# A change to a kernel

A Trainium2 kernel in raw Bass. Each change is traced through the code before it is run; then its result is given, and at the end why.

## The inputs

From the reference program:

~~~python
kernel_name = 'mk_hybrid_d1_jaxref_r8_02cb15'
~~~

The reference program's inputs, by name, type and shape:

~~~text
L0_attn_a_x: float32 [2, 1024, 256]
L0_attn_a_w_qkv: float32 [256, 288]
L0_attn_a_b_qkv: float32 [288]
L0_attn_a_w_fc: float32 [256, 256]
L0_attn_a_b_fc: float32 [256]
L0_attn_b_Wq: float32 [256, 256]
L0_attn_b_Wk: float32 [256, 256]
L0_attn_b_Wv: float32 [256, 256]
L0_attn_b_Wo: float32 [256, 256]
L0_ffn_w12: float32 [8, 256, 256]
L0_ffn_w3: float32 [8, 256, 128]
L0_ffn_router_w: float32 [8, 256]
L0_ffn_expert_bias: float32 [8]
L0_ffn_sw1: float32 [1024, 256]
L0_ffn_sw2: float32 [1024, 256]
L0_ffn_sw3: float32 [256, 1024]
~~~

## The kernel

This version passes the check below. Parts that the changes do not touch are left out, as marked.

~~~python
from contextlib import ExitStack
import numpy as np
import concourse.bass as bass
from concourse import mybir
F32 = mybir.dt.float32
F32R = mybir.dt.float32r
BF16 = mybir.dt.bfloat16
U16 = mybir.dt.uint16
U32 = mybir.dt.uint32
ACT = mybir.ActivationFunctionType
ALU = mybir.AluOpType
AX = mybir.AxisListType
NB, N, E = 2, 1024, 256
H, D = 16, 16
P = 128
T = NB * N
TT = T // P
CH = 512
NCH = T // CH
TC = CH // P
KE = E // P
G = H // 4
STEPS = NB * G
QT = N // P
HALF = QT // 2
NEXP = 8
UNITS = 16
FS = UNITS * NCH
EPS = 1e-5
NEG = -1e30
ROWS = 96
ALIBI = 6
PRODUCTS = [(0, 0), (1, 0), (2, 0), (0, 1), (1, 1), (0, 2)]
RUNS = [(0, 3), (3, 5), (5, 6)]
SBANKS = 3
KM_BANKS = (0, 1, 2)
SU_BANKS = (3, 6, 7)
def score_units():
    units = []
    for qt in range(QT):
        if qt >= HALF:
            units += [(qt, 0, j, 1, CH, False) for j in range(4)]
        width = P * (qt % HALF + 1)
        share = min(4, CH // width)
        units += [(qt, qt // HALF, j, share, width, True) for j in range(0, 4, share)]
    return units
SU = score_units()
NSU = len(SU) + 1
QUADS = [(kt, part) for kt in range(QT) for part in range(kt // HALF, 2)]
PIECES = 4 * len(QUADS)
LAST_QUAD = (QUADS.index((HALF - 1, 0)), QUADS.index((QT - 1, 1)))
def queries(q):
    kt, part = QUADS[q]
    return max(CH * part, P * kt), CH * (part + 1)
def last_quad(S, q):
    kt, part = QUADS[q]
    same = [n for n, (k, a) in enumerate(QUADS) if a == part and k % 2 == kt % 2]
    at = same.index(q)
    n = len(QUADS) * S + same[at - 1] - (len(QUADS) if at == 0 else 0)
    return n if n >= 0 else None
# ... lines 61 to 74 left out
FC_BEHIND = {10 + 3 * t: t for t in range(QT)}
PV_LAG = 2
PV_BEHIND = 1
INVERT_AT, DIVIDE_AT = (3, 21), (14, 34)
QKV = [[("kv", 0), ("q", 0), ("q", 1)],
       [("q", 0), ("q", 1), ("k", 0), ("k", 1), ("v", 0), ("v", 1)]]
SPLIT = [3, 4]
STATS_AT = (5, 7)
PBUFS = 6
def qkv_index(l, c, m):
    return (l and NCH * len(QKV[0])) + len(QKV[l]) * c + m
def split_index(l, c, m):
    return (l and NCH * SPLIT[0]) + SPLIT[l] * c + m
def turns(l, s):
    return (l and len(range(s % SBANKS, STEPS, SBANKS))), s // SBANKS + 1
def wait(eng, sem, count):
    if not isinstance(count, int) or count > 0:
        eng.wait_ge(sem, count)
def split_product(pe, out, terms):
    for n, (lh, ll, rh, rl) in enumerate(terms):
        pe.matmul(out, lh, rh, start=n == 0, stop=False)
        pe.matmul(out, ll, rh, start=False, stop=False)
        last = pe.matmul(out, lh, rl, start=False, stop=n == len(terms) - 1)
    return last
def program(nc, x, w_a, b_a, fc_a, b_fc, w_b, fc_b, w_units, router, ebias, iota, consts, slopes, krows, out):
    x_v = x.rearrange("b (t p) e -> p (b t) e", p=P)
    out_v = out.rearrange("b (t p) e -> p (b t) e", p=P)
    w_a_v = w_a.rearrange("(k p) m -> p k m", p=P)
    w_b_v = w_b.rearrange("(k p) m -> p k m", p=P)
    router_v = router.rearrange("(k p) m -> p k m", p=P)
    q_parts = [nc.dram_tensor(f"q_parts{l}", (NB, 3, D, H, N), BF16).ap() for l in range(2)]
    inverses = nc.dram_tensor("inverses", (2 * STEPS, 2, 4, CH), F32).ap()
    k_parts = [nc.dram_tensor(f"k_parts{l}", (NB, 3, D, (1, H)[l], N), BF16).ap() for l in range(2)]
    with ExitStack() as ctx:
        def sb(name, shape, dt):
            return ctx.enter_context(nc.sbuf_tensor(name, shape, dt))
        def sem(name):
            return ctx.enter_context(nc.semaphore(name))
        xs = sb("xs", [P, TT, E], F32)
        st = sb("st", [P, TT, 6], F32)
        mv = sb("mv", [P, TT, 2], F32)
        ve = sb("ve", [P, TT], F32)
        rstd = sb("rstd", [P, TT], F32)
        zero = sb("zero", [P, 1], F32)
        mhalf = sb("mhalf", [P, TC], F32)
        cst = sb("cst", [P, 3, P], F32)
        ident = cst[:, 0, :]
        cstb = sb("cstb", [P, 3, P], BF16)
        identb, mask_q, mask_k = cstb[:, 0, :], cstb[:, 1, :], cstb[:, 2, :]
        bias_a = sb("bias_a", [P, 3], F32)
        wraw = sb("wraw", [P, KE, 768], F32)
        wp_h, wp_l = (sb(f"wp_{n}", [P, KE, 768], F32R) for n in "hl")
        wfc = sb("wfc", [P, G // 2, E], F32)
        bias_fc = sb("bias_fc", [P, E], F32)
        rt_h, rt_l = (sb(f"rt_{n}", [P, KE, P], F32R) for n in "hl")
        vp = sb("vp", [P, TT, H, 32], F32)
        ebb = sb("ebb", [P, NEXP], F32)
        iota8 = sb("iota8", [P, NEXP], F32)
        comb = sb("comb", [P, TT, UNITS], F32)
        mc = sb("mc", [P, 2, 4, QT], F32)
        mab = sb("mab", [P, 2, 2, 4, HALF], F32)
        nmx = sb("nmx", [32, 2, 3, P], BF16)
        nmr = sb("nmr", [32, P], F32)
        xn = sb("xn", [P, 2, TC, E], F32)
        ou = sb("ou", [P, N], F32)
        sums = sb("sums", [32, 2, 2, CH // 8], F32)
        kb = 1024
        size = [32 * kb, 32 * kb, 48 * kb]
        base = [((nc.sbuf_base + 63) // 64) * 64]
        for n in size:
            base.append(base[-1] + n)
        ctx.enter_context(nc.sbuf_tensor("arena", [P, base[-1] - nc.sbuf_base], mybir.dt.uint8))
        def region(r, plan):
            at, found = base[r], []
            for name, shape, dt in plan:
                found.append(nc.alloc_sbuf_tensor_at(name, shape, dt, offset=at))
                at += int(np.prod(shape[1:])) * (2 if dt == BF16 else 4)
            assert at <= base[r] + size[r], (name, at - base[r])
            return found
        (pt,) = region(0, [("pt", [P, 2, 4, N], F32)])
        xt_h, xt_l = region(0, [(f"xt_{n}", [P, KE, T], F32R) for n in "hl"])
        ot, inv = region(1, [("ot", [P, G // 2, T], F32), ("inv", [P, 2, N], F32)])
        yb, yr, hml = region(1, [("yb", [P, 2, CH], F32), ("yr", [P, 2, CH], F32), ("hml", [P, PBUFS, 3, CH], BF16)])
        sg8, sc, sel, eq0, eq1, top, idx, idf, ssum = region(1, [
            ("sg8", [NEXP, NCH, CH], F32), ("sc", [P, TT, NEXP], F32), ("sel", [P, TT, NEXP], F32),
            ("eq0", [P, TT, NEXP], F32), ("eq1", [P, TT, NEXP], F32), ("top", [P, TT, 8], F32),
            ("idx", [P, TT, 8], U32), ("idf", [P, TT, 2], F32), ("ssum", [P, 2, TT], F32)])
        qs, ks = region(2, [(f"{n}s", [P, SBANKS, 4, N], BF16) for n in "qk"])
        wr, = region(2, [("wr", [P, 2, 768], F32)])
        wu_h, wu_l = (nc.alloc_sbuf_tensor_at(f"wu_{n}", [P, 2, 768], F32R, offset=base[2] + (6 + 6 * m) * kb)
                      for m, n in enumerate("hl"))
        hf, sg = (nc.alloc_sbuf_tensor_at(n, [P, 2, CH], F32, offset=base[2] + (18 + 4 * m) * kb)
                  for m, n in enumerate(("hf", "sg")))
        hh, hl = (nc.alloc_sbuf_tensor_at(n, [P, 2, CH], F32R, offset=base[2] + (26 + 4 * m) * kb)
                  for m, n in enumerate(("hh", "hl")))
        st_ps = [ctx.enter_context(nc.psum_tensor(f"st_ps{n}", [P, N], F32)) for n in range(2)]
        o_ps = ctx.enter_context(nc.psum_tensor("o_ps", [P, N], F32))
        su_ps = [ctx.enter_context(nc.psum_tensor(f"su_ps{n}", [P, CH], F32)) for n in range(2)]
        bank = [st_ps[0][:, 0:CH], st_ps[0][:, CH:N], st_ps[1][:, 0:CH], st_ps[1][:, CH:N],
                o_ps[:, 0:CH], o_ps[:, CH:N], su_ps[0][:, :], su_ps[1][:, :]]
        x_in = [sem(f"x_in{c}") for c in range(NCH)]
        bias_in, router_in, inv_zeroed, bias_added = (sem(n) for n in ("bias_in", "router_in", "inv_zeroed", "bias_added"))
        const_in, wraw_in, wfc_in, unit_in = sem("const_in"), sem("wraw_in"), sem("wfc_in"), [sem("unit_in0"), sem("unit_in1")]
        const_ready, w_split, unit_split, ones_set = sem("const_ready"), sem("w_split"), sem("unit_split"), sem("ones_set")
        ln_stats, ln_aggr, ln_var, ln_rstd, xn_done = (sem(n) for n in ("ln_stats", "ln_aggr", "ln_var", "ln_rstd", "xn_done"))
        tr_done, xth_done, xtl_done = sem("tr_done"), sem("xth_done"), sem("xtl_done")
        qkv_done, evac_done, vt_done, vc_done = sem("qkv_done"), sem("evac_done"), sem("vt_done"), sem("vc_done")
        high_done, rest_done, mid_done, parts_done = (sem(n) for n in ("high_done", "rest_done", "mid_done", "parts_done"))
        parts_out = [sem(f"parts_out{n}") for n in range(PBUFS)]
        stk_in = [sem(f"stk_in{n}") for n in range(SBANKS)]
        max_in = [sem(f"max_in{n}") for n in range(SBANKS)]
        keys_in = [sem("keys_in0"), sem("keys_in1")]
        su_ready, su_used, mc_done, nm_step, nm_done = (sem(n) for n in ("su_ready", "su_used", "mc_done", "nm_step", "nm_done"))
        st_ready, p_ready, pv_done, ou_done, inv_done, ot_done = (
            sem(n) for n in ("st_ready", "p_ready", "pv_done", "ou_done", "inv_done", "ot_done"))
        odd_done = sem("odd_done")
        sums_in, inv_out, inv_in = sem("sums_in"), sem("inv_out"), sem("inv_in")
        fc_done, fc_added = sem("fc_done"), sem("fc_added")
        rt_done, sig_done, rtt_done, rt_used, rt_step, comb_done = (
            sem(n) for n in ("rt_done", "sig_done", "rtt_done", "rt_used", "rt_step", "comb_done"))
        g_ready, u_ready, silu_done, h_done, hh_done, hl_done, down_done, added = (
            sem(n) for n in ("g_ready", "u_ready", "silu_done", "h_done", "hh_done", "hl_done", "down_done", "added"))
        out_sent = sem("out_sent")
        def step_no(l, s):
            return STEPS * l + s
        def stk_count(l, s):
            before, own = turns(l, s)
            return 16 * (len(RUNS) * before + (len(RUNS), 2 * len(RUNS) + 1)[l] * own)
        def max_count(l, s):
            before, own = turns(l, s)
            return 16 * 3 * (before + own)
        def tr_bank(p, c, k):
            i = KE * c + k
            banks = 2 if p % 2 else 4
            return bank[4 - banks + i % banks], i - banks if i >= banks else None
        def batch_parts_out(l, b, n):
            return 16 * len(range(n, split_index(l, NCH // NB * (b + 1), 0), PBUFS))
        block = ctx.enter_context(nc.Block())
        @block.sync
        def _(sp):
            for c in range(NCH):
                sp.dma_start(xs[:, TC * c:TC * c + TC, :], x_v[:, TC * c:TC * c + TC, :]).then_inc(x_in[c], 16)
                if c == 0:
                    sp.dma_start(cst[:, :, :], consts).then_inc(const_in, 16)
                    sp.dma_start(wraw[:, :, 0:3 * P], w_a_v).then_inc(wraw_in, 16)
                    sp.dma_start(bias_a[:, :], b_a).then_inc(bias_in, 16)
            sp.dma_start(ebb[:, :], ebias.partition_broadcast(P)).then_inc(router_in, 16)
            sp.dma_start(iota8[:, :], iota).then_inc(router_in, 16)
            sp.dma_start(bias_fc[:, :], b_fc.partition_broadcast(P)).then_inc(wfc_in, 16)
            sp.dma_start(wfc[:, :, :], fc_a).then_inc(wfc_in, 16)
            sp.wait_ge(w_split, 2)
            sp.dma_start(wraw[:, :, 0:P], router_v).then_inc(wraw_in, 16)
            def send_parts(l, c):
                for m in range(SPLIT[l]):
                    kind, mt = QKV[l][m]
                    n = split_index(l, c, m)
                    sp.wait_ge(parts_done, n + 1)
                    parts = q_parts if kind == "q" else k_parts
                    b, late = divmod(c, NCH // NB)
                    dst = parts[l][b].rearrange("t d h n -> (d h) t n")
                    rows = D if kind == "kv" else P
                    sp.dma_start(dst[rows * mt:rows * mt + rows, :, CH * late:CH * late + CH],
                                 hml[0:rows, n % PBUFS, :, :]).then_inc(parts_out[n % PBUFS], 16)
            def load_stack(l, s):
                b, g = divmod(s, G)
                r = s % SBANKS
                if s >= SBANKS:
                    sp.wait_ge(st_ready, PIECES * (step_no(l, s - SBANKS) + 1))
                for first, end in RUNS:
                    for stack, parts in ((qs, q_parts), (ks, k_parts))[:1 + l]:
                        if parts is q_parts:
                            src = parts[l][b, 0:end - first, :, 4 * g:4 * g + 4, :]
                        else:
                            pk = PRODUCTS[first][1]
                            src = parts[l][b, pk:pk + 1, :, 4 * g:4 * g + 4, :].to_broadcast([end - first, D, 4, N])
                        sp.dma_start(stack[D * first:D * end, r, :, :], src).then_inc(stk_in[r], 16)
                if l:
                    sp.dma_start(qs[ROWS:ROWS + ALIBI, r, :, :].bitcast(U16),
                                 slopes[:, 4 * g:4 * g + 4, :]).then_inc(stk_in[r], 16)
            def load_key_rows():
                sp.dma_start(ks[ROWS:ROWS + ALIBI + 3, :, :, :].rearrange("p r j n -> p (r j) n").bitcast(U16),
                             krows.unsqueeze(1).to_broadcast([ALIBI + 3, 4 * SBANKS, N])).then_inc(keys_in[0], 16)
            def load_keys(b):
                for first, end in RUNS:
                    pk = PRODUCTS[first][1]
                    sp.dma_start(ks[D * first:D * end, b, 0, :],
                                 k_parts[0][b, pk:pk + 1, :, 0, :].to_broadcast([end - first, D, N])).then_inc(keys_in[b], 16)
                sp.dma_start(ks[ROWS:ROWS + 3, b, 0, :].bitcast(U16), krows[ALIBI:, :]).then_inc(keys_in[b], 16)
            def send_maxima(l, s):
                r, S = s % SBANKS, step_no(l, s)
                sp.wait_ge(nm_done, S + 1)
                for part in range(3):
                    row = ROWS + l * ALIBI + part
                    sp.dma_start(qs[row:row + 1, r, :, :], nmx[:, S % 2, part, :]).then_inc(max_in[r], 16)
            def gather_sums(S, part):
                sp.wait_ge(ou_done, 2 * S + part + 1)
                sp.dma_start(sums[:, 0, part, :], ou[D * (1 - S % 2):P:32, CH * part:CH * part + CH]).then_inc(sums_in, 16)
            def spread_inverses(S, part):
                sp.wait_ge(inv_done, 2 * S + part + 1)
                sp.dma_start(inverses[S, part], sums[:, 1, part, :]).then_inc(inv_out, 16)
                sp.wait_ge(inv_out, 16 * (2 * S + part + 1))
                if S % STEPS == 0 and part == 0:
                    sp.wait_ge(inv_zeroed, S // STEPS + 1)
                for j in range(4):
                    row = 32 * j + D * (S % 2)
                    sp.dma_start(inv[row:row + D, S % 2, CH * part:CH * part + CH],
                                 inverses[S, part, j].partition_broadcast(D)).then_inc(inv_in, 16)
            def attention(l):
                if l:
                    sp.wait_ge(added, TC * FS)
                    load_key_rows()
                for b in range(NB):
                    for c in range(NCH // NB * b, NCH // NB * (b + 1)):
                        send_parts(l, c)
                    for n in range(PBUFS):
                        sp.wait_ge(parts_out[n], batch_parts_out(l, b, n))
                    if l == 0:
                        load_keys(b)
                    if b == 0:
                        load_stack(l, 0)
                    else:
                        for s in range(1, SBANKS):
                            load_stack(l, s)
                if l == 0:
                    sp.wait_ge(w_split, 4)
                    sp.dma_start(wraw[:, :, :], w_b_v).then_inc(wraw_in, 16)
                send_maxima(l, 0)
                for s in range(STEPS):
                    S = step_no(l, s)
                    if s:
                        spread_inverses(S - 1, 0)
                        gather_sums(S - 1, 1)
                    if s >= 1 and s + 2 < STEPS:
                        load_stack(l, s + 2)
                    if s:
                        spread_inverses(S - 1, 1)
                    gather_sums(S, 0)
                    if s + 1 < STEPS:
                        send_maxima(l, s + 1)
                S = step_no(l, STEPS - 1)
                spread_inverses(S, 0)
                sp.wait_ge(st_ready, PIECES * STEPS * (l + 1))
                for u in range(2):
                    sp.dma_start(wr[:, u, :], w_units[u]).then_inc(unit_in[u], 16)
                gather_sums(S, 1)
                spread_inverses(S, 1)
                if l == 0:
                    sp.wait_ge(fc_done, TT // 2)
                    sp.dma_start(wfc[:, :, :], fc_b).then_inc(wfc_in, 16)
            def experts(f):
                with sp.Fori(1, UNITS // 2) as i:
                    for u in range(2):
                        sp.wait_ge(unit_split, 2 * (UNITS * f) + 4 * i + 2 * u - 2)
                        sp.dma_start(wr[:, u, :], w_units[2 * i + u]).then_inc(unit_in[u], 16)
            attention(0)
            experts(0)
            attention(1)
            experts(1)
            for c in range(NCH):
                sp.wait_ge(added, TC * (2 * FS - NCH + c + 1))
                sp.dma_start(out_v[:, TC * c:TC * c + TC, :], xs[:, TC * c:TC * c + TC, :]).then_inc(out_sent, 16)
            sp.wait_ge(out_sent, 16 * NCH)
        @block.gpsimd
        def _(pool):
            pool.memset(mhalf[:, :], -0.5).then_inc(ones_set, 1)
            pool.memset(zero[:, :], 0.0).then_inc(ones_set, 1)
            pool.memset(comb[:, :, :], 1.0).then_inc(ones_set, 1)
            def rstds(p, first=0, end=NCH):
                for c in range(first, end):
                    t = slice(TC * c, TC * c + TC)
                    pool.wait_ge(ln_aggr, TT * p + TC * (c + 1))
                    pool.tensor_scalar(ve[:, t], mv[:, t, 1], EPS, None, ALU.add).then_inc(ln_var, 1)
                    pool.wait_ge(ln_var, NCH * p + c + 1)
                    pool.tensor_tensor(rstd[:, t], ve[:, t], mhalf[:, :], ALU.pow).then_inc(ln_rstd, 1)
            def last_parts(l):
                for y in range(split_index(l, 0, 0), split_index(l, NCH, 0)):
                    pool.wait_ge(mid_done, y + 1)
                    pool.tensor_tensor(hml[:, y % PBUFS, 2, :], yr[:, y % 2, :], hml[:, y % PBUFS, 1, :], ALU.subtract).then_inc(parts_done, 1)
            def zero_inverses(l):
                for n in range(PBUFS):
                    pool.wait_ge(parts_out[n], batch_parts_out(l, NB - 1, n))
                pool.memset(inv[:, :, :], 0.0).then_inc(inv_zeroed, 1)
            def add_bias():
                pool.wait_ge(wfc_in, 32)
                for t in range(TT):
                    pool.wait_ge(xn_done, t + 1)
                    pool.tensor_tensor(xs[:, t, :], xs[:, t, :], bias_fc[:, :], ALU.add).then_inc(bias_added, 1)
            def split_weights(n, hi, lo, m):
                if n:
                    pool.wait_ge(wraw_in, 16 * (n + 1))
                    pool.tensor_copy(hi, wraw[:, :, 0:m]).then_inc(w_split, 1)
                pool.wait_ge(w_split, 2 * n + 1)
                pool.tensor_tensor(lo, wraw[:, :, 0:m], hi.bitcast(F32), ALU.subtract).then_inc(w_split, 1)
            def split_unit(f, u, i):
                n = UNITS * f + 2 * i + u
                pool.wait_ge(unit_in[u], 16 * (UNITS // 2 * f + i + 1))
                if not isinstance(i, int):
                    pool.wait_ge(down_done, 4 * n - 4)
                pool.tensor_tensor(wu_h[:, u, :], wr[:, u, :], zero[:, :].to_broadcast([P, 768]), ALU.subtract).then_inc(unit_split, 1)
                pool.wait_ge(unit_split, 2 * n + 1)
                pool.tensor_tensor(wu_l[:, u, :], wr[:, u, :], wu_h[:, u, :].bitcast(F32), ALU.subtract).then_inc(unit_split, 1)
            def experts(f):
                with pool.Fori(1, UNITS // 2) as i:
                    for u in range(2):
                        split_unit(f, u, i)
            pool.wait_ge(ones_set, 3)
            rstds(0, 0, 1)
            split_weights(0, wp_h[:, :, 0:3 * P], wp_l[:, :, 0:3 * P], 3 * P)
            rstds(0, 1)
            last_parts(0)
            zero_inverses(0)
            split_weights(1, rt_h[:, :, :], rt_l[:, :, :], P)
            pool.wait_ge(qkv_done, NCH * len(QKV[0]))
            split_weights(2, wp_h[:, :, :], wp_l[:, :, :], 768)
            add_bias()
            rstds(1, 0, 2)
            split_unit(0, 0, 0)
            split_unit(0, 1, 0)
            rstds(1, 2)
            experts(0)
            rstds(2)
            last_parts(1)
            zero_inverses(1)
            rstds(3, 0, 2)
            split_unit(1, 0, 0)
            split_unit(1, 1, 0)
            rstds(3, 2)
            experts(1)
        @block.tensor
        def _(pe):
            def transpose_chunk(p, c):
                pe.wait_ge(xn_done, TT * p + TC * (c + 1))
                for k in range(KE):
                    out_b, before = tr_bank(p, c, k)
                    if before is not None:
                        pe.wait_ge(xtl_done, KE * NCH * p + before + 1)
                    for t in range(TC):
                        last = pe.transpose(out_b[:, P * t:P * t + P], xn[:, c % 2, t, P * k:P * k + P], ident)
                    last.then_inc(tr_done, 1)
            def qkv(l):
                transpose_chunk(2 * l, 0)
                transpose_chunk(2 * l, 1)
                pe.wait_ge(w_split, 2 + 4 * l)
                if l:
                    pe.wait_ge(added, TC * FS)
                for c in range(NCH):
                    pe.wait_ge(xtl_done, KE * (NCH * 2 * l + c + 1))
                    tok = slice(CH * c, CH * c + CH)
                    for m, (kind, mt) in enumerate(QKV[l]):
                        n = qkv_index(l, c, m)
                        out_b = bank[4 + n % 4]
                        wait(pe, evac_done, n - 3)
                        if l == 0 and (n - 4) >= 0 and (n - 4) % 3 == 0:
                            pe.wait_ge(vc_done, (n - 4) // 3 + 1)
                        if kind == "v":
                            for t in range(2):
                                tt = TC * c + 2 * mt + t
                                ts = slice(P * tt, P * tt + P)
                                last = split_product(pe, out_b[:, E * t:E * t + E], [
                                    (xt_h[:, k, ts], xt_l[:, k, ts], wp_h[:, k, 2 * E:], wp_l[:, k, 2 * E:]) for k in range(KE)])
                        else:
                            col = P * (m if l == 0 else {"q": 0, "k": 2}[kind] + mt)
                            last = split_product(pe, out_b, [
                                (wp_h[:, k, col:col + P], wp_l[:, k, col:col + P], xt_h[:, k, tok], xt_l[:, k, tok])
                                for k in range(KE)])
                        last.then_inc(qkv_done, 1)
                    if l == 0:
                        n = qkv_index(l, c, 0)
                        pe.wait_ge(evac_done, n + 1)
                        for t in range(TC):
                            last = pe.transpose(bank[4 + n % 4][:, 32 * t:32 * t + 32],
                                                yb[0:32, split_index(l, c, 0) % 2, P * t:P * t + P], ident[0:32, 0:32])
                        last.then_inc(vt_done, 1)
                    if c + 2 < NCH:
                        transpose_chunk(2 * l, c + 2)
            def key_stack(l, s):
                return (lambda j: ks[:, s // G, 0, :]) if l == 0 else (lambda j: ks[:, s % SBANKS, j, :])
            def query_major(l, s, u):
                qt, half, j0, share, width, diagonal = SU[u]
                n = NSU * step_no(l, s) + u
                if u == 0:
                    pe.wait_ge(stk_in[s % SBANKS], stk_count(l, s))
                    if l == 0 and s == G:
                        pe.wait_ge(keys_in[1], 16 * (len(RUNS) + 1))
                out_b = bank[SU_BANKS[n % len(SU_BANKS)]]
                wait(pe, su_used, n - len(SU_BANKS) + 1)
                rows = ROWS + l * ALIBI
                for a in range(share):
                    c0 = a * width
                    last = pe.matmul(out_b[:, c0:c0 + width], qs[0:rows, s % SBANKS, j0 + a, P * qt:P * qt + P],
                                     key_stack(l, s)(j0 + a)[0:rows, CH * half:CH * half + width],
                                     start=True, stop=not diagonal)
                    if diagonal:
                        last = pe.matmul(out_b[:, c0 + width - P:c0 + width], identb, mask_q, start=False, stop=True)
                last.then_inc(su_ready, 1)
            def transpose_maxima(l, s):
                S = step_no(l, s)
                n = NSU * S + NSU - 1
                pe.wait_ge(mc_done, S + 1)
                pe.wait_ge(su_used, n - len(SU_BANKS) + 1)
                pe.transpose(bank[SU_BANKS[n % len(SU_BANKS)]][0:32, 0:P], mc[:, S % 2, :, :].rearrange("p j t -> p (j t)"), ident).then_inc(su_ready, 1)
            def key_major(l, s, q, j):
                n = PIECES * step_no(l, s) + 4 * q + j
                if q == 0 and j == 0:
                    pe.wait_ge(max_in[s % SBANKS], max_count(l, s))
                wait(pe, p_ready, n - len(KM_BANKS) + 1)
                rows = ROWS + l * ALIBI + 3
                kt, part = QUADS[q]
                lo, hi = queries(q)
                diagonal = lo == P * kt
                last = pe.matmul(bank[KM_BANKS[n % len(KM_BANKS)]][:, lo - CH * part:hi - CH * part], key_stack(l, s)(j)[0:rows, P * kt:P * kt + P],
                                 qs[0:rows, s % SBANKS, j, lo:hi], start=True, stop=not diagonal)
                if diagonal:
                    last = pe.matmul(bank[KM_BANKS[n % len(KM_BANKS)]][:, lo - CH * part:lo - CH * part + P], identb, mask_k, start=False, stop=True)
                last.then_inc(st_ready, 1)
            def values(l, s, q):
                S = step_no(l, s)
                b, g = divmod(s, G)
                kt, part = QUADS[q]
                if kt == 0:
                    wait(pe, ou_done, 2 * S - 1 + part)
                pe.wait_ge(p_ready, PIECES * S + 4 * q + 4)
                lo, hi = queries(q)
                for j in range(4):
                    last = pe.matmul(o_ps[32 * j:32 * j + 32, lo:hi], vp[:, QT * b + kt, 4 * g + j if l else 4 * (g % 2), :],
                                     pt[:, kt % 2, j, lo:hi], start=kt == 0,
                                     stop=kt == (QT if part else HALF) - 1)
                last.then_inc(pv_done, 1)
            def attention(l):
                pe.wait_ge(evac_done, qkv_index(l, NCH - 1, len(QKV[l]) - 1) + 1)
                if l == 0:
                    pe.wait_ge(vc_done, NCH)
                pe.wait_ge(keys_in[0], 16 * (len(RUNS) + 1 + l))
                for u in range(NSU - 1):
                    query_major(l, 0, u)
                transpose_maxima(l, 0)
                for ahead, u in UNITS_BEFORE:
                    query_major(l, ahead, u)
                for n in range(PIECES * STEPS):
                    s, piece = divmod(n, PIECES)
                    q, j = divmod(piece, 4)
                    key_major(l, s, q, j)
                    if j == PV_BEHIND and n // 4 >= PV_LAG:
                        values(l, *divmod(n // 4 - PV_LAG, len(QUADS)))
                    for ahead, u in UNITS_BEHIND[n]:
                        if u < len(SU):
                            query_major(l, ahead, u)
                        else:
                            transpose_maxima(l, ahead)
                    if s == STEPS - 1 and piece in FC_BEHIND:
                        output_projection(l, FC_BEHIND[piece])
                for q in range(len(QUADS) - PV_LAG, len(QUADS)):
                    values(l, STEPS - 1, q)
            def output_projection(l, tt):
                n, t = divmod(TT * l + tt, 2)
                if tt == 0:
                    pe.wait_ge(wfc_in, 16 * (l + 2))
                    pe.wait_ge(su_used, NSU * STEPS * (l + 1))
                if tt in (0, QT, QT + HALF):
                    pe.wait_ge(ot_done, 2 * STEPS * l + {0: 2 * G, QT: 2 * STEPS - 1, QT + HALF: 2 * STEPS}[tt])
                if t == 0 and tt >= 4:
                    pe.wait_ge(fc_added, n - 1)
                for i in range(G // 2):
                    last = pe.matmul(bank[6 + n % 2][:, E * t:E * t + E], ot[:, i, P * tt:P * tt + P], wfc[:, i, :],
                                     start=i == 0, stop=i == G // 2 - 1)
                if t:
                    last.then_inc(fc_done, 1)
            def route(f, c):
                if c == 0:
                    pe.wait_ge(w_split, 4)
                    pe.wait_ge(ou_done, 2 * STEPS * (f + 1))
                if c == 2:
                    pe.wait_ge(fc_added, TT // 2 * (f + 1))
                pe.wait_ge(xtl_done, KE * (NCH * (2 * f + 1) + c + 1))
                tok = slice(CH * c, CH * c + CH)
                split_product(pe, bank[4 + c], [(rt_h[:, k, :], rt_l[:, k, :], xt_h[:, k, tok], xt_l[:, k, tok])
                                                for k in range(KE)]).then_inc(rt_done, 1)
            def transpose_scores(f, c):
                pe.wait_ge(sig_done, NCH * f + c + 1)
                for t in range(TC):
                    last = pe.transpose(bank[4 + c][:, NEXP * t:NEXP * t + NEXP], sg8[:, c, P * t:P * t + P], ident[0:NEXP, 0:NEXP])
                last.then_inc(rtt_done, 1)
            def between(l):
                p = 2 * l + 1
                for c in range(2):
                    transpose_chunk(p, c)
                    output_projection(l, QT + 2 * c)
                    output_projection(l, QT + 2 * c + 1)
                up(l, 0, 0)
                route(l, 0)
                route(l, 1)
                transpose_chunk(p, 2)
                for tt in range(QT + HALF, TT):
                    output_projection(l, tt)
                route(l, 2)
                transpose_chunk(p, 3)
                route(l, 3)
                up(l, 0, 1)
                for c in range(NCH):
                    transpose_scores(l, c)
            def up(f, i, e):
                s = FS * f + 8 * i + e
                u, c = divmod(e, NCH)
                tok = slice(CH * c, CH * c + CH)
                if c == 0:
                    pe.wait_ge(unit_split, 2 * (UNITS * f + 2 * i + u + 1))
                wait(pe, h_done, s - 1)
                for a, ready in enumerate((g_ready, u_ready)):
                    split_product(pe, bank[2 * (e % 2) + a], [
                        (wu_h[:, u, E * a + P * k:E * a + P * k + P], wu_l[:, u, E * a + P * k:E * a + P * k + P],
                         xt_h[:, k, tok], xt_l[:, k, tok]) for k in range(KE)]).then_inc(ready, 1)
            def down(f, i, e):
                s = FS * f + 8 * i + e
                u, c = divmod(e, NCH)
                pe.wait_ge(hl_done, s + 1)
                wait(pe, added, TC * (s - 1))
                for t in range(TC):
                    ts = slice(P * t, P * t + P)
                    last = split_product(pe, bank[4 + 2 * (e % 2) + t // 2][:, E * (t % 2):E * (t % 2) + E], [
                        (hh[:, e % 2, ts], hl[:, e % 2, ts], wu_h[:, u, 2 * E:], wu_l[:, u, 2 * E:])])
                last.then_inc(down_done, 1)
            def experts(f):
                for e in range(8):
                    if e > 1:
                        up(f, 0, e)
                    if e == 0:
                        pe.wait_ge(rt_used, NCH * (f + 1))
                    else:
                        down(f, 0, e - 1)
                with pe.Fori(1, UNITS // 2) as i:
                    for e in range(8):
                        up(f, i, e)
                        if e:
                            down(f, i, e - 1)
                        else:
                            down(f, i - 1, 7)
                down(f, UNITS // 2 - 1, 7)
            pe.wait_ge(const_ready, 3)
            pe.wait_ge(ones_set, 4)
            for l in range(2):
                qkv(l)
                attention(l)
                between(l)
                experts(l)
        @block.scalar
        def _(act):
            def x_hi(p, c):
                for k in range(KE):
                    n = KE * (NCH * p + c) + k
                    act.wait_ge(tr_done, n + 1)
                    act.copy(xt_h[:, k, CH * c:CH * c + CH], tr_bank(p, c, k)[0]).then_inc(xth_done, 1)
            def qkv(l):
                x_hi(2 * l, 0)
                x_hi(2 * l, 1)
                for c in range(NCH):
                    for m, (kind, mt) in enumerate(QKV[l]):
# ... lines 631 to 647 left out
                        wait(act, rest_done, y - 1)
                        if l == 0 and m == 2:
                            act.wait_ge(vt_done, c + 1)
                        act.activation(yb[:, y % 2, :], src, ACT.Identity, **bias).then_inc(evac_done, 1)
                    if c + 2 < NCH:
                        x_hi(2 * l, c + 2)
            def attention(l):
                def take_output(S, part):
                    act.wait_ge(pv_done, len(QUADS) * S + 1 + LAST_QUAD[part])
                    wait(act, ot_done, 2 * S + part - 1)
                    act.copy(ou[:, CH * part:CH * part + CH], o_ps[:, CH * part:CH * part + CH]).then_inc(ou_done, 1)
                for s in range(STEPS):
                    S = step_no(l, s)
                    for n in range(PIECES):
                        q, j = divmod(n, 4)
                        kt, part = QUADS[q]
                        lo, hi = queries(q)
                        i = PIECES * S + n
                        act.wait_ge(st_ready, i + 1)
                        if last_quad(S, q) is not None:
                            act.wait_ge(pv_done, last_quad(S, q) + 1)
                        act.activation(pt[:, kt % 2, j, lo:hi], bank[KM_BANKS[i % len(KM_BANKS)]][:, lo - CH * part:hi - CH * part], ACT.Exp,
                                       scale=1 / np.sqrt(D)).then_inc(p_ready, 1)
                        if s and n == 4 * PV_LAG - 1:
                            take_output(S - 1, 1)
                        if n == 4 * (LAST_QUAD[0] + PV_LAG + 1) - 1:
                            take_output(S, 0)
                take_output(step_no(l, STEPS - 1), 1)
            def route(f, first, end):
                for c in range(first, end):
                    act.wait_ge(rt_done, NCH * f + c + 1)
                    act.activation(sg8[:, c, :], bank[4 + c][0:NEXP, :], ACT.Sigmoid).then_inc(sig_done, 1)
            def hidden(f, i, e):
                s = FS * f + 8 * i + e
                act.wait_ge(g_ready, s + 1)
                wait(act, h_done, s - 1)
                act.activation(sg[:, e % 2, :], bank[2 * (e % 2)], ACT.Silu).then_inc(silu_done, 1)
                act.wait_ge(h_done, s + 1)
                wait(act, down_done, s - 1)
                act.copy(hh[:, e % 2, :], hf[:, e % 2, :]).then_inc(hh_done, 1)
            def experts(f):
                for e in range(8):
                    hidden(f, 0, e)
                with act.Fori(1, UNITS // 2) as i:
                    for e in range(8):
                        hidden(f, i, e)
# ... lines 694 to 703 left out
            for l in range(2):
                qkv(l)
                attention(l)
                for c in range(3):
                    x_hi(2 * l + 1, c)
# ... lines 709 to 713 left out
        def _(dve):
            def stats(p, c):
                if p == 0:
                    dve.wait_ge(x_in[c], 16)
                elif p % 2:
                    dve.wait_ge(fc_added, TT // 2 * (p // 2) + 2 * (c + 1))
                else:
                    dve.wait_ge(added, TC * (FS * (p // 2) - NCH + c + 1))
                for t in range(TC * c, TC * c + TC):
                    dve.bn_stats(st[:, t, :], xs[:, t, :]).then_inc(ln_stats, 1)
                for t in range(TC * c, TC * c + TC):
                    dve.wait_ge(ln_stats, TT * p + t + 1)
                    dve.bn_aggr(mv[:, t, :], st[:, t, :]).then_inc(ln_aggr, 1)
            def normalise(p, c):
                dve.wait_ge(ln_rstd, NCH * p + c + 1)
                wait(dve, tr_done, KE * (NCH * p + c - 1))
                for t in range(TC):
                    tt = TC * c + t
                    dve.tensor_scalar(xn[:, c % 2, t, :], xs[:, tt, :], mv[:, tt, 0:1], rstd[:, tt:tt + 1],
                                      ALU.subtract, ALU.mult).then_inc(xn_done, 1)
            def lows(p, c):
                for k in range(KE):
                    n = KE * (NCH * p + c) + k
                    dve.wait_ge(xth_done, n + 1)
                    dve.tensor_tensor(xt_l[:, k, CH * c:CH * c + CH], tr_bank(p, c, k)[0],
                                      xt_h[:, k, CH * c:CH * c + CH].bitcast(F32), ALU.subtract).then_inc(xtl_done, 1)
            def split(l, c, m):
                y = split_index(l, c, m)
                dve.wait_ge(evac_done, qkv_index(l, c, m) + 1)
                dve.wait_ge(high_done, y + 1)
                wait(dve, parts_done, y - 1)
                dve.tensor_tensor(yr[:, y % 2, :], yb[:, y % 2, :], hml[:, y % PBUFS, 0, :], ALU.subtract).then_inc(rest_done, 1)
                dve.wait_ge(rest_done, y + 1)
                dve.tensor_copy(hml[:, y % PBUFS, 1, :], yr[:, y % 2, :]).then_inc(mid_done, 1)
            def split_chunk(l, c):
                for m in range(SPLIT[l]):
                    split(l, c, m)
                if l == 0:
                    n = qkv_index(l, c, 0)
                    dve.wait_ge(vt_done, c + 1)
                    src = bank[4 + n % 4][:, 0:32 * TC].rearrange("p (t m) -> p t m", m=32)[:, :, D:32]
                    dve.tensor_copy(vp[:, TC * c:TC * c + TC, 0, 0:D], src)
                    dve.tensor_copy(vp[:, TC * c:TC * c + TC, 4, D:32], src).then_inc(vc_done, 1)
# ... lines 757 to 775 left out
            def maximum(l, s, u):
                qt, half, j0, share, width, _ = SU[u]
                S = step_no(l, s)
                n = NSU * S + u
                dve.wait_ge(su_ready, n + 1)
                if qt < HALF:
                    to = mc[:, S % 2, j0:j0 + share, qt]
                else:
                    to = mab[:, S % 2, half, j0:j0 + share, qt - HALF]
                dve.tensor_reduce(to, bank[SU_BANKS[n % len(SU_BANKS)]][:, 0:share * width].rearrange("p (j k) -> p j k", j=share),
                                  AX.X, ALU.max).then_inc(su_used, 1)
            def maxima_parts(l, s):
                S = step_no(l, s)
# ... lines 789 to 801 left out
            def invert(S, part):
                dve.wait_ge(sums_in, 16 * (2 * S + part + 1))
                dve.reciprocal(sums[:, 1, part, :], sums[:, 0, part, :]).then_inc(inv_done, 1)
            def divide(l, s, part):
                b, g = divmod(s, G)
                n0 = N * b + CH * part
                half = slice(CH * part, CH * part + CH)
                dve.wait_ge(inv_in, 64 * (2 * step_no(l, s) + part + 1))
                own = ot[:, g // 2, n0:n0 + CH]
                if g % 2 == 0:
                    dve.tensor_tensor(own, ou[:, half], inv[:, 0, half], ALU.mult).then_inc(ot_done, 1)
                else:
                    n = 2 * (STEPS // 2 * l + s // 2) + part
                    dve.tensor_tensor(ou[:, half], ou[:, half], inv[:, 1, half], ALU.mult).then_inc(odd_done, 1)
                    dve.wait_ge(odd_done, n + 1)
                    dve.tensor_tensor(own, own, ou[:, half], ALU.add).then_inc(ot_done, 1)
            def attention(l):
                for u in range(NSU - 1):
                    maximum(l, 0, u)
                maxima_parts(l, 0)
                for s in range(STEPS):
                    if s + 1 < STEPS:
                        for u in range(NSU - 1):
                            for part in range(2):
                                if s and u == INVERT_AT[part]:
                                    invert(step_no(l, s - 1), part)
                                if s and u == DIVIDE_AT[part]:
                                    divide(l, s - 1, part)
                            maximum(l, s + 1, u)
                        maxima_parts(l, s + 1)
                invert(step_no(l, STEPS - 2), 0)
                divide(l, STEPS - 2, 0)
                invert(step_no(l, STEPS - 2), 1)
            def add_projection(l, q):
                n = TT // 2 * l + q
                dve.wait_ge(fc_done, n + 1)
                if l == 0 and q == 0:
                    dve.wait_ge(bias_added, TT)
                pair = xs[:, 2 * q:2 * q + 2, :].rearrange("p t e -> p (t e)")
                dve.tensor_tensor(pair, bank[6 + n % 2], pair, ALU.add).then_inc(fc_added, 1)
            def between(l):
# ... lines 843 to 851 left out
                normalise(p, 1)
                invert(step_no(l, STEPS - 1), 0)
                divide(l, STEPS - 1, 0)
                lows(p, 0)
                add_projection(l, 4)
                invert(step_no(l, STEPS - 1), 1)
                lows(p, 1)
                add_projection(l, 5)
# ... lines 860 to 872 left out
                def shape(ap):
                    return ap.unsqueeze(2).to_broadcast([P, TT, NEXP])
# ... lines 875 to 908 left out
            def hidden(f, i, e):
                s = FS * f + 8 * i + e
                a = e % 2
                dve.wait_ge(silu_done, s + 1)
                dve.wait_ge(u_ready, s + 1)
                wait(dve, hl_done, s - 1)
                dve.tensor_tensor(hf[:, a, :], bank[2 * a + 1], sg[:, a, :], ALU.mult).then_inc(h_done, 1)
                dve.wait_ge(hh_done, s + 1)
                dve.tensor_tensor(hl[:, a, :], hf[:, a, :], hh[:, a, :].bitcast(F32), ALU.subtract).then_inc(hl_done, 1)
            def add(f, i, e):
                s = FS * f + 8 * i + e
                u, c = divmod(e, NCH)
                dve.wait_ge(down_done, s + 1)
                wait(dve, added, TC * (s - NCH + 1))
                for t in range(TC):
                    tt = TC * c + t
                    col = 2 * i + u
                    dve.scalar_tensor_tensor(xs[:, tt, :], bank[4 + 2 * (e % 2) + t // 2][:, E * (t % 2):E * (t % 2) + E],
                                             comb[:, tt, bass.ds(col, 1)], xs[:, tt, :], ALU.mult, ALU.add).then_inc(added, 1)
            def experts(f):
                for e in range(8):
                    hidden(f, 0, e)
                    if e:
                        add(f, 0, e - 1)
                    route(f, e)
                last = UNITS // 2 - 1
                with dve.Fori(1, last) as i:
                    for e in range(8):
                        hidden(f, i, e)
                        if e:
                            add(f, i, e - 1)
                        else:
                            add(f, i - 1, 7)
                for e in range(8):
                    hidden(f, last, e)
                    add(f, last if e else last - 1, (e - 1) % 8)
                    if f == 0 and e in STATS_AT:
                        stats(2, STATS_AT.index(e))
                if f == 0:
                    normalise(2, 0)
                add(f, UNITS // 2 - 1, 7)
            for l in range(2):
                qkv(l)
                attention(l)
                between(l)
                experts(l)
def parts_of(a):
    found = []
    for _ in range(3):
        bits = a.astype(np.float32).view(np.uint32) & 0xFFFF0000
        found.append((bits >> 16).astype(np.uint16))
        a = a - bits.view(np.float32)
    return found
# ... lines 962 to 977 left out
def kernel(**inputs):
    import concourse.bacc as bacc
    from concourse.bass_utils import run_bass_kernel_spmd
    def get(name):
        return np.asarray(inputs["L0_" + name])
    w_qkv, b_qkv = get("attn_a_w_qkv"), get("attn_a_b_qkv")
    def by_dim(w):
        return w.reshape(-1, H, D).transpose(0, 2, 1).reshape(w.shape)
    w_a = np.concatenate([w_qkv[:, E:], w_qkv[:, :P - 2 * D], by_dim(w_qkv[:, :E])], 1)
    b_a = np.concatenate([b_qkv[E:], b_qkv[:P - 2 * D], by_dim(b_qkv[:E])]).reshape(3, P).T
    def fc_rows(w):
        return w.reshape(G // 2, 2, 4, D, E).transpose(2, 1, 3, 0, 4).reshape(P, G // 2, E)
# ... lines 990 to 993 left out
    def unit_weights(gate, upw, down):
        def rows(w):
            return w.T.reshape(KE, P, P).transpose(1, 0, 2).reshape(P, E)
        return np.concatenate([rows(gate), rows(upw), down.T], 1)
# ... lines 998 to 1008 left out
    args = [nc.dram_tensor(k, v.shape, mybir.dt.from_np(v.dtype), kind="ExternalInput").ap() for k, v in arrays.items()]
    args.append(nc.dram_tensor("out_dram", (NB, N, E), F32, kind="ExternalOutput").ap())
# ... lines 1011 to 1014 left out
~~~

## The check

Each version is built for the chip and then run in the instruction-level simulator with its race detector on. The run must end, and the outputs must be finite and agree with the reference within bounds. A version can fail by a data race, a semaphore race, a deadlock, NaN or inf, wrong values, a read of memory that it has not written, or a refusal by the build. The simulator fills memory that was never written with NaN and refuses most reads of bytes that still belong to an earlier tile.

## Change 1, to the kernel above

~~~diff
--- before.py
+++ after.py
@@ -266,19 +266,6 @@
                 for part in range(3):
                     row = ROWS + l * ALIBI + part
                     sp.dma_start(qs[row:row + 1, r, :, :], nmx[:, S % 2, part, :]).then_inc(max_in[r], 16)
-            def gather_sums(S, part):
-                sp.wait_ge(ou_done, 2 * S + part + 1)
-                sp.dma_start(sums[:, 0, part, :], ou[D * (1 - S % 2):P:32, CH * part:CH * part + CH]).then_inc(sums_in, 16)
-            def spread_inverses(S, part):
-                sp.wait_ge(inv_done, 2 * S + part + 1)
-                sp.dma_start(inverses[S, part], sums[:, 1, part, :]).then_inc(inv_out, 16)
-                sp.wait_ge(inv_out, 16 * (2 * S + part + 1))
-                if S % STEPS == 0 and part == 0:
-                    sp.wait_ge(inv_zeroed, S // STEPS + 1)
-                for j in range(4):
-                    row = 32 * j + D * (S % 2)
-                    sp.dma_start(inv[row:row + D, S % 2, CH * part:CH * part + CH],
-                                 inverses[S, part, j].partition_broadcast(D)).then_inc(inv_in, 16)
             def attention(l):
                 if l:
                     sp.wait_ge(added, TC * FS)
@@ -300,24 +287,13 @@
                     sp.dma_start(wraw[:, :, :], w_b_v).then_inc(wraw_in, 16)
                 send_maxima(l, 0)
                 for s in range(STEPS):
-                    S = step_no(l, s)
-                    if s:
-                        spread_inverses(S - 1, 0)
-                        gather_sums(S - 1, 1)
                     if s >= 1 and s + 2 < STEPS:
                         load_stack(l, s + 2)
-                    if s:
-                        spread_inverses(S - 1, 1)
-                    gather_sums(S, 0)
                     if s + 1 < STEPS:
                         send_maxima(l, s + 1)
-                S = step_no(l, STEPS - 1)
-                spread_inverses(S, 0)
                 sp.wait_ge(st_ready, PIECES * STEPS * (l + 1))
                 for u in range(2):
                     sp.dma_start(wr[:, u, :], w_units[u]).then_inc(unit_in[u], 16)
-                gather_sums(S, 1)
-                spread_inverses(S, 1)
                 if l == 0:
                     sp.wait_ge(fc_done, TT // 2)
                     sp.dma_start(wfc[:, :, :], fc_b).then_inc(wfc_in, 16)
@@ -354,6 +330,29 @@
                 for n in range(PBUFS):
                     pool.wait_ge(parts_out[n], batch_parts_out(l, NB - 1, n))
                 pool.memset(inv[:, :, :], 0.0).then_inc(inv_zeroed, 1)
+            def gather_sums(S, part):
+                pool.wait_ge(ou_done, 2 * S + part + 1)
+                pool.dma_start(sums[:, 0, part, :], ou[D * (1 - S % 2):P:32, CH * part:CH * part + CH]).then_inc(sums_in, 16)
+            def spread_inverses(S, part):
+                pool.wait_ge(inv_done, 2 * S + part + 1)
+                pool.dma_start(inverses[S, part], sums[:, 1, part, :]).then_inc(inv_out, 16)
+                pool.wait_ge(inv_out, 16 * (2 * S + part + 1))
+                if S % STEPS == 0 and part == 0:
+                    pool.wait_ge(inv_zeroed, S // STEPS + 1)
+                for j in range(4):
+                    row = 32 * j + D * (S % 2)
+                    pool.dma_start(inv[row:row + D, S % 2, CH * part:CH * part + CH],
+                                 inverses[S, part, j].partition_broadcast(D)).then_inc(inv_in, 16)
+            def attention(l):
+                for s in range(STEPS):
+                    S = step_no(l, s)
+                    if s:
+                        gather_sums(S - 1, 1)
+                        spread_inverses(S - 1, 1)
+                    gather_sums(S, 0)
+                    if s + 1 < STEPS:
+                        spread_inverses(S, 0)
+                gather_sums(step_no(l, STEPS - 1), 1)
             def add_bias():
                 pool.wait_ge(wfc_in, 32)
                 for t in range(TT):
@@ -387,18 +386,24 @@
             pool.wait_ge(qkv_done, NCH * len(QKV[0]))
             split_weights(2, wp_h[:, :, :], wp_l[:, :, :], 768)
             add_bias()
+            attention(0)
             rstds(1, 0, 2)
+            spread_inverses(step_no(0, STEPS - 1), 0)
             split_unit(0, 0, 0)
+            spread_inverses(step_no(0, STEPS - 1), 1)
+            rstds(1, 2)
             split_unit(0, 1, 0)
-            rstds(1, 2)
             experts(0)
             rstds(2)
             last_parts(1)
             zero_inverses(1)
+            attention(1)
             rstds(3, 0, 2)
+            spread_inverses(step_no(1, STEPS - 1), 0)
             split_unit(1, 0, 0)
+            spread_inverses(step_no(1, STEPS - 1), 1)
+            rstds(3, 2)
             split_unit(1, 1, 0)
-            rstds(3, 2)
             experts(1)
         @block.tensor
         def _(pe):
~~~

### Trace

1. The diff, hunk by hunk.
- Hunk 1 removes `gather_sums` and `spread_inverses` from the sync block (`ou`, `sums`, `inverses`, `inv`; semaphores `sums_in`, `inv_out`, `inv_in`).
- Hunk 2 removes their calls from sync's `attention`. `load_stack`, `send_maxima`, the `wr` loads and the `wfc` load stay.
- Hunk 3 defines both helpers on Pool with the same operands, plus a Pool `attention(l)` that orders gathers and spreads.
- Hunk 4 inserts `attention(0)` after `add_bias()` and `attention(1)` after `zero_inverses(1)`. It places the two last spreads among `rstds` and `split_unit`, and moves `rstds(1, 2)` and `rstds(3, 2)` before the second `split_unit`.

2. Operands. The DMAs move SBUF to SBUF, SBUF to DRAM and DRAM to SBUF, all F32, with no cast and no PSUM. A plain DMA from Pool is legal (SWDGE). `sums` is [32, 64] per part and the `ou` slice is 4 rows of 512, 2048 elements each. STEPS = 2 * 4 = 8. Nothing here is refused.

3. Does sync lose an order that its remaining DMAs needed? `load_stack(l, s + 2)` overwrites slot (s+2)%3, last used by step s-1, and still has `sp.wait_ge(st_ready, PIECES * (step_no(l, s - SBANKS) + 1))`. `send_maxima(l, s + 1)` waits `nm_done`, and its slot was released by the `load_stack(l, s + 1)` issued earlier on sync. The `wr` loads land in the `qs` region behind `sp.wait_ge(st_ready, PIECES * STEPS * (l + 1))`. Closed. Whether `maxima_parts` guards `nmx` rests partly on left-out lines.

4. Pool's `attention(0)` at its first trips. s=0: gather(0,0) waits ou_done 1, then spread(0,0) waits inv_done 1. s=1: gather(0,1) waits ou_done 2, spread(0,1) waits inv_done 2, gather(1,0) waits ou_done 3, spread(1,0) waits inv_done 3. ACT's `take_output(1, 0)` needs ot_done 1, which is `divide` of (0,0), which needs inv_in 64, which spread(0,0) has issued. The chain advances. `inv_zeroed` 1 comes from Pool's own earlier `zero_inverses(0)`.

A middle trip, s=4: gather(3,1), spread(3,1), gather(4,0), spread(4,0). Each gather follows a spread whose `inv_done` wait is met only after DVE's `dve.wait_ge(sums_in, 16 * (2 * S + part + 1))` for the previous gather. One gather is in flight at a time.

5. The last trip, s=7 in layer 0: gather(6,1), spread(6,1), gather(7,0). `if s + 1 < STEPS` is 8 < 8, false, so spread(7,0) is skipped. The loop ends and `gather_sums(step_no(l, STEPS - 1), 1)` issues gather(7,1). In the old sync order, `spread_inverses(S, 0)` stood between gather(7,0) and gather(7,1), and carried the wait inv_done >= 15. That wait is now absent between them.

6. Is gather(7,1) ordered after completion of gather(7,0) some other way?
- Its only wait is `pool.wait_ge(ou_done, 2 * S + part + 1)`, that is ou_done 16.
- ou_done 16 comes from `take_output(7, 1)`, which waits pv_done and ot_done 2*7+1-1 = 14. ot_done 14 is the divide of (6,1), which rests on inv_in 64*14 and not on gather(7,0).
- pv_done comes from PE `values`, which rests on p_ready and ou_done. ou_done 15 precedes gather(7,0) as its own condition; it is not a consequence of it.
- The projections PE interleaves wait ot_done 8, fc_added at small counts, wfc_in and su_used. None needs sums_in 240.
- DVE first waits for sums_in 16*15 = 240 in `invert(step_no(l, STEPS - 1), 0)` in `between`, after `normalise(p, 1)`. No producer of ou_done 16 requires that instruction to have run; the first projection gated by ot_done 15 is tt=8, after all `values`.

So nothing orders the two transfers.

7. What can that do to `sums_in`? Before gather(7,0) the count is at 224. gather(7,0) adds 16 and gather(7,1) adds 16, both on `sums_in`. `invert(7, 0)` waits for 240. With, for example, 10 increments from gather(7,0) and 6 from gather(7,1), the wait passes while part of `sums[:, 0, 0, :]` has not landed. The Trainium skill's page "DMA: Bandwidth & Descriptors" describes exactly this: two DMAs in flight that share a semaphore let an intermediate wait pass early. It also states that two DMAs on one queue are not ordered in completion, so the shared Pool queue does not help. This is a wait that different increments can meet. The corresponding read of `sums[:, 0, 0, :]` by `reciprocal` then lacks a guaranteed writer order too, as a consequence.

8. Is the passing code exposed to the same thing elsewhere? `x_in` has one semaphore per chunk, `stk_in` one per slot with a wait for the full total, and `inv_out` is waited after each DMA. `sums_in` in the old order had the spread between gathers. The new pair is the exception.

9. `inv_in` and `inv_out` at the tail. spread(7,0) waits inv_done 15 and issues four DMAs toward 64*15. spread(7,1) waits inv_done 16, which is `invert(7, 1)`, after `divide` of (7,0) on DVE consumed inv_in 960. `pool.wait_ge(inv_out, ...)` follows each store. Both close.

10. Can Pool block forever at the tail? `add_bias()` runs before `attention(0)`, so `bias_added` is complete for `add_projection(0, 0)`. `split_weights(2, ...)` needs wraw_in 48, which sync sends after w_split 4, before its step loop. `rstds(1, 0, 2)` now sits behind gather(7,1), hence behind ot_done 14. The divide of (6,1) and the first `normalise` lie in left-out lines of `between`; if that divide followed `normalise(p, 0)` there would be a cycle, and the printed lines do not show it.

After that, spread(7,0) feeds `divide` (7,0) and ot_done 15, PE projects tt=8 to 11, then `up(l, 0, 0)` needs unit_split 2 from `split_unit(0, 0, 0)`, which comes before spread(7,1). spread(7,1) needs inv_done 16, after `lows(p, 0)` and `add_projection(l, 4)`, both reachable. `rstds(1, 2)` follows it, and its stats need fc_added 6 for chunk 2, which comes with `add_projection(l, 5)`, and fc_added 8 for chunk 3. No printed cycle.

11. Layer 1 repeats the tail with S=15: gather(15,0) and gather(15,1) adjacent, wait 16*31 = 496, same fault. `zero_inverses(1)` precedes `attention(1)` on Pool, and spread(8,0) waits inv_zeroed 2.

12. Weighing. The values would likely come out right on a timeline where gather(7,0) lands long before gather(7,1) is issued, but the race detector judges order, not timing. The missing order on `sums_in` holds on every schedule and is met in layer 0. The possible cycle through unprinted lines ranks below it, and the data race on `sums` is a consequence of the same gap. The forecast is a semaphore race on `sums_in` at gather(7,0) and gather(7,1).

Verdict before the run: it fails with a semaphore race (chance of passing: 8 in 100).

### Result

The version failed with a semaphore race.

~~~text
SemaphoreRace: DVE (I-11537) waits for semaphore $159 sums_in >= 240, which can be met by Pool (I-635) (incremented it to 240) and also by Pool (I-637) (incremented it to 256): on hardware the wait may pass after either.
~~~

## Trying a fix

Steps 5 to 7 found this fault. The wait for 240 is DVE's in `invert` of part 0 at S=7; Pool's I-635 is gather(7,0), reaching 240, and I-637 is gather(7,1), reaching 256, with no completion wait between them. Step 11's pair at S=15 needs the same order.

~~~diff
--- before.py
+++ after.py
@@ -333,4 +333,5 @@
             def gather_sums(S, part):
                 pool.wait_ge(ou_done, 2 * S + part + 1)
+                wait(pool, sums_in, 16 * (2 * S + part))
                 pool.dma_start(sums[:, 0, part, :], ou[D * (1 - S % 2):P:32, CH * part:CH * part + CH]).then_inc(sums_in, 16)
             def spread_inverses(S, part):
~~~

Before gather(7,1) Pool now waits for 16 * 15 = 240, so its increments follow those that DVE's wait counts; gather(15,1) waits likewise for 496. The first gather skips the zero count. Each wait asks only for gathers already issued, so it adds no cycle. The remaining risk is a fault this one hid, such as the position of divide(6,1) in left-out lines, although the reported second increment suggests that Pool got past that point. Chance of passing: 87 in 100.

The patched version passed the check.

The pass confirms that the added wait closes the race and that no cycle through the left-out lines of `between`, which the forecast had to guess at, blocks the run; the patched version was not run on a chip. The patch cures the fault. Only the two tail gathers gain order; the very first gather has nothing to wait for, and at every other gather the wait is already implied by the spread before it. It gives up the overlap of the last two gathers in each layer. No other place needs mending.

## Why change 1 failed

A wait for at least a count is safe from an increment ordered after the wait, or after the increments that it counted; the second tail gather had neither order. The Trainium skill's page "DMA: Bandwidth & Descriptors" gives the reason: two DMAs in flight that share a semaphore can fill an intermediate count together.

Before the change, `spread_inverses(S, 0)` on sync stood between the two gathers. Its wait for `inv_done` is met only after the matching `invert` has passed its own `sums_in` wait.

On a chip. DVE could invert stale bytes of `sums[:, 0, 0, :]`. The compute between the two gathers makes that rare in practice, likely; not run.

The trace in hindsight. The forecast before the change was run was right. Steps 5 and 6 decided it: the skipped spread at s=7, then the finding that `ou_done` 16 rests on `ot_done` 14 and not on the first gather. Step 7's start count and increments fit the message.

Step 10 left open a cycle through the left-out lines of `between`. The patched version keeps the same Pool order and passes, so no such cycle blocks the run in the simulator. Step 3 left the `nmx` guard to left-out lines of `maxima_parts`; that pass shows no race there either. The message names only the pair in layer 0, but the added line covers the pair of step 11 in layer 1 too.

To carry over. When a wait counts one DMA's increments on a semaphore but not those of a later DMA, check at every trip, and above all at a loop end that skips a step, that the later DMA is issued only after that wait has passed or after the earlier DMA's full count has been awaited, directly or through a consumer.
